# A change to a kernel

A Trainium2 kernel in Tile for eight cores. Each change is traced through the code before it is run; then its result is given, and at the end why.

## The inputs

From the reference program:

~~~python
kernel_name = 'mk_xattn_seq_d1_seqx_r2_13e2b8'
_drawn_inputs = setup_float32
def setup_float32(seed: int=0):
    np.random.seed(seed)
    _w = jnp.asarray
    def _rec_inputs():
        import jax
        import jax.numpy as jnp
        _rk = jax.random.key(0)
        x = -0.0002928 + 1 * jax.random.normal(jax.random.fold_in(_rk, 1), (8, 1024, 512), jnp.float32)
        _lenS = 1024 - jax.random.randint(jax.random.fold_in(_rk, 7), (8,), 0, max(1, 1024 // 4) + 1, jnp.int32)
        _lenS2 = 64 - jax.random.randint(jax.random.fold_in(_rk, 8), (8,), 0, max(1, 64 // 4) + 1, jnp.int32)
        _ctx_1024P = jax.random.normal(jax.random.fold_in(_rk, 11), (8, 16, 512), jnp.float32)
        _ctx_1024c = jax.random.dirichlet(jax.random.fold_in(_rk, 511), 0.3 * jnp.ones((16,), jnp.float32), (8, 64))
        _ctx_1024t = jnp.einsum('bsk,bkd->bsd', _ctx_1024c, _ctx_1024P)
        _ctx_1024t = _ctx_1024t * jax.lax.rsqrt(jnp.mean(jnp.square(_ctx_1024t)) + 1e-12) * 0.953939
        ctx_1024 = -1.39393e-06 + 0.999914 * (_ctx_1024t + 0.3 * jax.random.normal(jax.random.fold_in(_rk, 611), (8, 64, 512), jnp.float32))
        return (x, ctx_1024)
    x, ctx_1024 = _rec_inputs()
    def _L0_xattn_setup():
        import jax, jax.numpy as jnp
        import numpy as np
        D_MODEL = 512
        NUM_HEADS = 16
        D_K = D_MODEL // NUM_HEADS
        LN_EPS = 1e-05
        key = jax.random.key(0)
        ks = jax.random.split(key, 9)
        B, S = (2, 1024)
        scale = 1.0 / np.sqrt(D_MODEL)
        return {'query': jax.random.normal(ks[0], (B, S, D_MODEL), jnp.float32), 'key': jax.random.normal(ks[1], (B, S, D_MODEL), jnp.float32), 'value': jax.random.normal(ks[2], (B, S, D_MODEL), jnp.float32), 'w_q': jax.random.normal(ks[3], (D_MODEL, D_MODEL), jnp.float32) * scale, 'w_k': jax.random.normal(ks[4], (D_MODEL, D_MODEL), jnp.float32) * scale, 'w_v': jax.random.normal(ks[5], (D_MODEL, D_MODEL), jnp.float32) * scale, 'w_o': jax.random.normal(ks[6], (D_MODEL, D_MODEL), jnp.float32) * scale, 'b_o': jnp.zeros((D_MODEL,), jnp.float32), 'ln_gamma': jnp.ones((D_MODEL,), jnp.float32), 'ln_beta': jnp.zeros((D_MODEL,), jnp.float32)}
    _L0_xattn_all = _L0_xattn_setup()
    _L0_xattn_in = {k: v for k, v in _L0_xattn_all.items() if k in ('w_q', 'w_k', 'w_v', 'w_o', 'b_o', 'ln_gamma', 'ln_beta')}
    del _L0_xattn_all
    return {'x': x, 'ctx_1024': ctx_1024, 'L0_xattn_w_q': _L0_xattn_in['w_q'], 'L0_xattn_w_k': _L0_xattn_in['w_k'], 'L0_xattn_w_v': _L0_xattn_in['w_v'], 'L0_xattn_w_o': _L0_xattn_in['w_o'], 'L0_xattn_b_o': _L0_xattn_in['b_o'], 'L0_xattn_ln_gamma': _L0_xattn_in['ln_gamma'], 'L0_xattn_ln_beta': _L0_xattn_in['ln_beta']}
def setup_float32(seed=0):
    import zlib
    import numpy as np
    out = dict(_drawn_inputs(seed))
    spreads = {'L0_xattn_b_o': (0.0, 0.1),
     'L0_xattn_ln_gamma': (1.0, 0.2),
     'L0_xattn_ln_beta': (0.0, 0.1)}
    factors = {}
    for name, (base, spread) in spreads.items():
        noise = np.random.default_rng([zlib.crc32(name.encode()), seed]).standard_normal(out[name].shape)
        drawn = base * np.exp(spread * noise) if base else spread * noise
        out[name] = jnp.asarray(drawn.astype(out[name].dtype))
    for name, factor in factors.items():
        out[name] = (out[name] * factor).astype(out[name].dtype)
    return out
def setup_inputs():
    return {k: jnp.asarray(v).astype(jnp.bfloat16) for k, v in setup_float32(0).items()}
~~~

## The kernel

This version passes the check below.

~~~python
from concourse import mybir, bass
from concourse.libnrt import PhysicalAddress, get_dma_mask_from_physical, logical_to_physical_core_id
from concourse.kernels.custom_comms.mesh import tile_mesh_allgather_device
from concourse.masks import make_identity
BF = mybir.dt.bfloat16
F32 = mybir.dt.float32
ALU = mybir.AluOpType
ACTF = mybir.ActivationFunctionType
ET = mybir.EngineType
NT = 8
EARLY = (1, 4, 5)
ORDER = (1, 4, 5, 2, 3, 6, 7)
SCALE = 1.0 / (32.0 ** 0.5)
WARM = 5
WARM2 = 2
FW = 16
RC_LO, RC_HI = 1e-20, 1e20
ALL_OK = 8 * 128 * NT * 16
def input_shard_spec():
    c = ("core_a", "core_b", "hbm")
    return {"x": (c, None, None), "ctx_1024": (c, None, None)}
def kernel(tc, ins, outs):
    nc = tc.nc
    x, ctx_in, out = ins["x"], ins["ctx_1024"], outs[0]
    wq, wk, wv, wo = (ins["L0_xattn_w_" + k] for k in "qkvo")
    b_o, gam, bet = ins["L0_xattn_b_o"], ins["L0_xattn_ln_gamma"], ins["L0_xattn_ln_beta"]
    outv = out.rearrange("b (j p) d -> p b j d", p=128)
    mm = nc.tensor.matmul
    PS = bass.MemoryType.PSUM
    with (
        tc.sbuf_pool(name="const", bufs=1) as cp,
        tc.sbuf_pool(name="work", bufs=3) as wp,
        tc.tile_pool(name="tp", bufs=2, space=PS) as tpp,
        tc.tile_pool(name="mmp", bufs=2, space=PS) as mmp,
        tc.tile_pool(name="scp", bufs=2, space=PS) as scp,
        tc.tile_pool(name="avp", bufs=1, space=PS) as avp,
    ):
        cnat = cp.tile([64, 512], BF, name="cnat")
        wT = {k: cp.tile([128, 4, 512], BF, name="wT" + k) for k in "qkvo"}
        xTr = cp.tile([128, 4, 768], BF, name="xTr")
        xt = [cp.tile([128, 2, 512], BF, name=f"x{i}") for i in range(4)]
        xv = x[0].rearrange("(j p) d -> p j d", p=128)
        bb = cp.tile([128, 512], BF, name="bb")
        gb = cp.tile([128, 512], BF, name="gb")
        be = cp.tile([128, 512], BF, name="be")
        def xload(s):
            nc.scalar.dma_start(out=xt[s][:], in_=xv[:, 2 * s:2 * s + 2, :])
        xload(0)
        for k, w in (("q", wq), ("k", wk), ("v", wv), ("o", wo)):
            nc.sync.dma_start_transpose(out=wT[k][:], in_=w[:])
        nc.sync.dma_start_transpose(out=xTr[:], in_=x[0, 256:1024, :])
        nc.scalar.dma_start(out=cnat[:], in_=ctx_in[0])
        nc.scalar.dma_start(out=bb[:], in_=b_o[:].partition_broadcast(128))
        nc.scalar.dma_start(out=gb[:], in_=gam[:].partition_broadcast(128))
        nc.scalar.dma_start(out=be[:], in_=bet[:].partition_broadcast(128))
        for i in range(1, 4):
            xload(i)
        ident = cp.tile([128, 128], BF, name="ident")
        make_identity(nc, ident[:])
        nc.scalar.preload_act_table_set("natural_log_exp_and_others")
        warm = cp.tile([128, 512], BF, name="warm")
        nc.vector.memset(warm[:], 0.0)
        epst = cp.tile([128, 1], F32, name="epst")
        nc.vector.memset(epst[:], 1e-5)
        def warmup(n):
            wps = mmp.tile([128, 512], F32, tag="mm", name="wps")
            for _ in range(n):
                mm(wps[:], lhsT=warm[:, 0:128], rhs=warm[:], start=True, stop=True)
        KB = cp.tile([128, 4, 2, 2, 64], BF, name="KB")
        nc.vector.memset(KB[:], 0.0)
        VB = cp.tile([128, 8, 66], BF, name="VB")
        nc.vector.memset(VB[:], 0.0)
        nc.vector.memset(VB[0:64, :, 32:33], 1.0)
        nc.vector.memset(VB[64:128, :, 65:66], 1.0)
        cT = cp.tile([128, 4, 2, 64], BF, name="cT")
        x01 = [cp.tile([128, 4, 128], BF, name=f"xT{i}") for i in range(2)]
        xT = [t[:] for t in x01] + [xTr[:, :, i * 128:(i + 1) * 128] for i in range(6)]
        QT = [cp.tile([128, 4, 128], BF, name=f"QT{i}") for i in range(NT)]
        EE = [cp.tile([128, 8, 128], BF, name=f"E{i}") for i in range(NT)]
        cxT = [cp.tile([128, 4, 128], BF, name=f"cxT{i}") for i in range(NT)]
        DR = cp.tile([128, NT, 16], F32, name="DR")
        xb = [cp.tile([128, 512], F32, name=f"xb{j}") for j in range(NT)]
        ob = [cp.tile([128, 512], BF, name=f"ob{i}") for i in range(NT)]
        every = [cp.tile([128, 7, 512], BF, name=f"ev{i}") for i in range(NT)]
        ones = cp.tile([128, 1], BF, name="ones")
        nc.vector.memset(ones[:], 1.0)
        fmine = cp.tile([1, FW], F32, name="fmine")
        nc.vector.memset(fmine[:], 0.0)
        fall = cp.tile([1, 8, FW], F32, name="fall")
        fsum = cp.tile([1, 1], F32, name="fsum")
        fint = cp.tile([1, 1], mybir.dt.int32, name="fint")
        vcopy, acopy = nc.vector.tensor_copy, nc.scalar.copy
        def do_c():
            t = tpp.tile([128, 4, 64], BF, tag="tp", name="tpc")
            for c in range(4):
                nc.tensor.transpose(t[:, c, :], cnat[:, c * 128:(c + 1) * 128], ident[0:64, 0:64])
            vcopy(cT[:, :, 0, :], t[:])
            acopy(cT[:, :, 1, :], t[:])
        def do_K():
            kp = mmp.tile([128, 4, 64], F32, tag="mm", name="kp")
            for m in range(4):
                for c in range(4):
                    mm(kp[:, m, :], lhsT=wT["k"][:, c, m * 128:(m + 1) * 128], rhs=cT[:, c, 0, :], start=(c == 0), stop=(c == 3))
            for g in range(4):
                (vcopy if g % 2 else acopy)(KB[32 * g:32 * g + 32, :, g // 2, g % 2, :], kp[32 * g:32 * g + 32, :, :])
        def do_V():
            vp = mmp.tile([128, 8, 2, 32], F32, tag="mm", name="vp")
            for c in range(4):
                mm(vp[:], lhsT=cT[:, c, :, :], rhs=wT["v"][:, c, :], start=(c == 0), stop=(c == 3))
            vcopy(VB[0:64, :, 0:32], vp[0:64, :, 0, :])
            acopy(VB[64:128, :, 33:65], vp[64:128, :, 1, :])
        def do_A(j, eng):
            t = tpp.tile([128, 4, 128], BF, tag="tp", name="tpx")
            for c in range(4):
                nc.tensor.transpose(t[:, c, :], xt[j // 2][:, j % 2, c * 128:(c + 1) * 128], ident[:])
            eng(x01[j][:], t[:])
        def do_B(j, eng):
            p = mmp.tile([128, 4, 128], F32, tag="mm", name="qp")
            for m in range(4):
                for c in range(4):
                    mm(p[:, m, :], lhsT=wT["q"][:, c, m * 128:(m + 1) * 128], rhs=xT[j][:, c, :], start=(c == 0), stop=(c == 3))
            eng(QT[j][:], p[:])
        def do_C(j):
            for h in range(2):
                p = scp.tile([128, 4, 128], F32, tag="sc", name="sp")
                for k in range(4):
                    mm(p[:, k, :], lhsT=KB[:, 2 * h + k // 2, k % 2, :, :], rhs=QT[j][:, 2 * h + k // 2, :], start=True, stop=True)
                nc.scalar.activation(EE[j][:, 4 * h:4 * h + 4, :], p[:], ACTF.Exp, scale=SCALE)
        cxs, tpe, ops, ys, mvs, rss, zs = {}, {}, {}, {}, {}, {}, {}
        def do_D(j):
            cx = cxs[j] = wp.tile([128, 2, 8, 32], BF, name="cx")
            a = avp.tile([128, 2, 512], F32, tag="av", name="av")
            for t in range(8):
                mm(a[:, t // 4, (t % 4) * 66:(t % 4 + 1) * 66], lhsT=EE[j][:, t, :], rhs=VB[:, t, :], start=True, stop=True)
            av = a[:, :, 0:264].rearrange("p b (h d) -> p b h d", d=33)
            r = DR[:, j].rearrange("p (b h) -> p b h", b=2)
            nc.vector.reciprocal(r, av[:, :, :, 32])
            nc.vector.tensor_tensor(cx[:], av[:, :, :, 0:32], r.unsqueeze(3).to_broadcast([128, 2, 8, 32]), op=ALU.mult)
        def do_E(j, eng):
            t = tpe[j] = tpp.tile([128, 4, 128], BF, tag="tp", name="tpcx")
            cxf = cxs[j].rearrange("p b h d -> p (b h d)")
            for m in range(4):
                nc.tensor.transpose(t[:, m, :], cxf[:, m * 128:(m + 1) * 128], ident[:])
            eng(cxT[j][:], t[:])
        def do_F(j, half=None):
            if half in (0, None):
                ops[j] = mmp.tile([128, 512], F32, tag="mm", name="op")
            for m in range(4) if half is None else (0, 1) if half == 0 else (2, 3):
                mm(ops[j][:], lhsT=cxT[j][:, m, :], rhs=wT["o"][:, m, :], start=(m == 0), stop=(m == 3))
        def do_Y(j):
            y = ys[j] = wp.tile([128, 512], F32, name="y")
            nc.vector.tensor_tensor(y[:], ops[j][:], xb[j][:], op=ALU.add)
        def do_S(j):
            do_S1(j)
            do_S2(j)
        def do_S1(j):
            st = wp.tile([128, 6], F32, name="st")
            nc.vector.bn_stats(st[:], ys[j][:])
            mv = mvs[j] = wp.tile([128, 2], F32, name="mv")
            nc.vector.bn_aggr(mv[:], st[:])
        def do_S2(j):
            mv = mvs[j]
            rs = rss[j] = wp.tile([128, 1], F32, name="rs")
            nc.scalar.activation(rs[:], mv[:, 1:2], ACTF.Ln, bias=epst[:])
            nc.scalar.activation(rs[:], rs[:], ACTF.Exp, scale=-0.5)
        def do_Z1(j):
            z = zs[j] = wp.tile([128, 512], BF, name="z")
            nc.vector.tensor_scalar(z[:], ys[j][:], mvs[j][:, 0:1], rss[j][:], op0=ALU.subtract, op1=ALU.mult)
        def do_Z2(j, ge=None, ae=None, send=True):
            z = zs[j]
            (ge or nc.vector).tensor_tensor(z[:], z[:], gb[:], op=ALU.mult)
            (ae or nc.vector).tensor_tensor(ob[j][:], z[:], be[:], op=ALU.add)
            if send:
                do_send(j)
        def do_xb(j):
            nc.gpsimd.tensor_tensor(xb[j][:], xt[j // 2][:, j % 2, :], bb[:], op=ALU.add)
        do_xb(0)
        do_xb(1)
        for k, t in enumerate([wT[w][0:1, 3, 511:512] for w in "qkvo"] + [xTr[0:1, 3, 767:768]]):
            nc.gpsimd.tensor_copy(fall[:, k, 0:1], t)
        cc_cm = tc.collective(replica_groups=[list(range(8))], shared_outs=[e[:] for e in every] + [fall[:]], sems=2 * NT + 1)
        cc = cc_cm.__enter__()
        def do_send(i):
            src = ob[i][:]
            for arm in tc.SwitchCoreId([ET.Pool, ET.SP], n=256):
                r = arm.logical % 8
                lg0 = (arm.logical - r) % 128
                me = arm.pa.phys
                if r != 0:
                    tp_ = logical_to_physical_core_id(lg0, arm.node_id_4, trn_type="TRN2")
                    pa = PhysicalAddress.from_phys(tp_, arm.node_id_4)
                    mask = get_dma_mask_from_physical(me, tp_)
                    g = 0 if r in EARLY else 1
                    dst = every[i][:, ORDER.index(r)]
                    cc.remote_dma(dst, src, remote_sem=cc.sems[2 * i + g], pid=pa.pnc, routing_id=pa.rid, dma_engine_mask=mask)
                else:
                    if i == 0:
                        cc.wait_entry_barrier(synchronizes=[e[:] for e in every])
                    tot = [0, 0]
                    for q in range(1, 8):
                        sp = logical_to_physical_core_id(lg0 + q, arm.node_id_4, trn_type="TRN2")
                        tot[0 if q in EARLY else 1] += bin(get_dma_mask_from_physical(sp, me)).count("1")
                    ev = every[i]
                    nc.sync.dma_start(out=outv[:, 0, i, :], in_=src)
                    cc.wait_inc(cc.sems[2 * i], tot[0], acquire=[ev[:, 0:3]])
                    nc.sync.dma_start(out=outv[:, 1, i, :], in_=ev[:, 0])
                    nc.sync.dma_start(out=outv[:, 4:6, i, :], in_=ev[:, 1:3])
                    cc.wait_inc(cc.sems[2 * i + 1], tot[1], acquire=[ev[:, 3:7]])
                    for k in range(2):
                        nc.sync.dma_start(out=outv[:, 2 + 4 * k:4 + 4 * k, i, :], in_=ev[:, 3 + 2 * k:5 + 2 * k])
        finc = []
        def do_flag():
            drf = DR.rearrange("p j h -> p (j h)")
            ok = cp.tile([128, NT * 16], F32, name="ok")
            okc = cp.tile([128, 1], F32, name="okc")
            okb = cp.tile([128, 1], BF, name="okb")
            nc.vector.tensor_scalar(ok[:], drf, RC_HI, None, op0=ALU.is_lt)
            nc.vector.scalar_tensor_tensor(ok[:], drf, RC_LO, ok[:], op0=ALU.is_gt, op1=ALU.mult, accum_out=okc[:])
            vcopy(okb[:], okc[:])
            fp = tpp.tile([1, 1], F32, tag="tp", name="fp")
            mm(fp[:], lhsT=okb[:], rhs=ones[:], start=True, stop=True)
            vcopy(fmine[:, 0:1], fp[:])
            finc.append(cc.remote_dma_broadcast_einops(fall[:], fmine[:], remote_sem=cc.sems[2 * NT], repeat="R p f -> S p R f"))
        def do_safe():
            mine = nc.dram_tensor("safe_mine", [1024, 512], BF)
            full = nc.dram_tensor("safe_full", [8, 1024, 512], BF)
            for j in range(NT):
                for h in range(2):
                    p = scp.tile([128, 8, 64], F32, tag="sc", name="sps")
                    for m in range(2):
                        mm(p[:, 4 * m:4 * m + 4, :], lhsT=QT[j][:, 2 * h + m, :], rhs=KB[:, 2 * h + m, :, :, :], start=True, stop=True)
                    mx = wp.tile([128, 8], F32, name="mx")
                    nc.vector.tensor_reduce(mx[:], p[:], axis=mybir.AxisListType.X, op=ALU.max)
                    e = wp.tile([128, 8, 64], F32, name="y")
                    nc.vector.tensor_tensor(e[:], p[:], mx.unsqueeze(2).to_broadcast([128, 8, 64]), op=ALU.subtract)
                    eb = wp.tile([128, 512], BF, name="cx")
                    nc.scalar.activation(eb[:], e.rearrange("p h k -> p (h k)"), ACTF.Exp, scale=SCALE)
                    t = tpp.tile([128, 4, 128], BF, tag="tp", name="tpe")
                    for k in range(4):
                        nc.tensor.transpose(t[:, k, :], eb[:, k * 128:(k + 1) * 128], ident[:])
                    vcopy(EE[j][:, 4 * h:4 * h + 4, :], t[:])
                do_D(j)
                do_E(j, vcopy)
                do_F(j)
                do_Y(j)
                do_S(j)
                do_Z1(j)
                do_Z2(j, send=False)
                nc.sync.dma_start(out=mine[j * 128:(j + 1) * 128, :], in_=ob[j][:])
            tile_mesh_allgather_device(tc, full[:], mine[:], replica_groups=[list(range(8))])
            nc.sync.dma_start(out=out[:], in_=full[:])
        gp = nc.gpsimd
        with tc.manual_schedule(engines={ET.PE, ET.Activation, ET.DVE}):
            warmup(WARM)
            do_A(0, vcopy)
            do_A(1, acopy)
            do_c()
            warmup(WARM2)
            do_B(0, vcopy)
            do_B(1, acopy)
            do_K()
            do_C(0)
            do_V()
            do_C(1)
            do_xb(2)
            do_D(0)
            do_D(1)
            do_E(0, acopy)
            do_F(0)
            do_Y(0)
            do_S(0)
            do_E(1, acopy)
            do_B(2, acopy)
            do_F(1)
            do_Z1(0)
            do_Z2(0)
            do_Y(1)
            do_S(1)
            do_C(2)
            do_B(3, acopy)
            pend = [1]
            for j in range(2, NT):
                if j + 1 < NT:
                    do_xb(j + 1)
                do_D(j)
                for i in pend:
                    do_Z1(i)
                    do_Z2(i, gp, gp)
                pend = []
                if j + 1 < NT:
                    do_C(j + 1)
                if j == NT - 1:
                    do_F(j - 1, 0)
                elif j > 2:
                    do_F(j - 1)
                    do_Y(j - 1)
                    do_S1(j - 1)
                if j + 2 < NT:
                    do_B(j + 2, acopy)
                do_E(j, acopy)
                if 2 < j < NT - 1:
                    do_S2(j - 1)
                    pend = [j - 1]
            do_F(6, 1)
            do_F(7)
            do_Y(6)
            do_S(6)
            do_Y(7)
            do_S1(7)
            do_Z1(6)
            do_Z2(6)
            do_S2(7)
            do_flag()
            do_Z1(7)
            do_Z2(7)
        cc.wait_inc(cc.sems[2 * NT], finc[0], acquire=[fall[:]])
        cc_cm.__exit__(None, None, None)
        nc.vector.tensor_reduce(fsum[:], fall[:, :, 0:1].rearrange("p r f -> p (r f)"), axis=mybir.AxisListType.X, op=ALU.add)
        nc.vector.tensor_copy(fint[:], fsum[:])
        total = nc.values_load(fint[0:1, 0:1], min_val=0, max_val=ALL_OK)
        with tc.If(total != ALL_OK, preferred_fallthrough_block=False):
            do_safe()
~~~

## The check

Each version is built for the chip and then run in the instruction-level simulator with its race detector on. The run must end, and the outputs must be finite and agree with the reference within bounds. A version can fail by a data race, a semaphore race, a deadlock, NaN or inf, wrong values, a read of memory that it has not written, or a refusal by the build. The simulator fills memory that was never written with NaN and refuses most reads of bytes that still belong to an earlier tile. Tile gives a tile its slot at its first write; tiles of one tag take their slots in the order in which the code first writes them, while other ready work may be reordered; a deadlock over slots is found when the kernel is built. The race detector takes semaphore waits and drains, with what follows from them, as order. Queue order serves between TensorE's matmuls and transposes, except in the row-tile case below; on another engine it does not order a compute instruction's write after an earlier compute instruction's read, whatever the distance. It also counts as data races, when nothing orders them, two engines on one PSUM bank and 32-partition quadrant, reads included; two matmuls from different row tiles of one tiling mode into one bank and quadrant; and two Pool instructions in which different Q7 cores both read or both write the same 16 partitions, the cores being counted from each operand's start partition. A wait on an engine's compute instruction covers its earlier compute instructions. Most reads of SBUF or PSUM bytes last written under another tensor's name are refused, padding included.

## Change 1, to the kernel above

~~~diff
--- before.py
+++ after.py
@@ -44,19 +44,20 @@
         gb = cp.tile([128, 512], BF, name="gb")
         be = cp.tile([128, 512], BF, name="be")
         def xload(s):
-            nc.scalar.dma_start(out=xt[s][:], in_=xv[:, 2 * s:2 * s + 2, :])
-        xload(0)
+            nc.sync.dma_start(out=xt[s][:], in_=xv[:, 2 * s:2 * s + 2, :])
+        nc.sync.dma_start(out=xt[0][:, 0], in_=xv[:, 0])
+        nc.scalar.dma_start(out=cnat[:], in_=ctx_in[0])
         for k, w in (("q", wq), ("k", wk), ("v", wv), ("o", wo)):
             nc.sync.dma_start_transpose(out=wT[k][:], in_=w[:])
+        nc.scalar.dma_start(out=xt[0][:, 1], in_=xv[:, 1])
         nc.sync.dma_start_transpose(out=xTr[:], in_=x[0, 256:1024, :])
-        nc.scalar.dma_start(out=cnat[:], in_=ctx_in[0])
-        nc.scalar.dma_start(out=bb[:], in_=b_o[:].partition_broadcast(128))
-        nc.scalar.dma_start(out=gb[:], in_=gam[:].partition_broadcast(128))
-        nc.scalar.dma_start(out=be[:], in_=bet[:].partition_broadcast(128))
         for i in range(1, 4):
             xload(i)
         ident = cp.tile([128, 128], BF, name="ident")
         make_identity(nc, ident[:])
+        vrow = cp.tile([1, 3, 512], BF, name="vrow")
+        for i, v in enumerate((b_o, gam, bet)):
+            nc.gpsimd.dma_start(out=vrow[:, i], in_=v[:].unsqueeze(0))
         nc.scalar.preload_act_table_set("natural_log_exp_and_others")
         warm = cp.tile([128, 512], BF, name="warm")
         nc.vector.memset(warm[:], 0.0)
@@ -66,12 +67,13 @@
             wps = mmp.tile([128, 512], F32, tag="mm", name="wps")
             for _ in range(n):
                 mm(wps[:], lhsT=warm[:, 0:128], rhs=warm[:], start=True, stop=True)
-        KB = cp.tile([128, 4, 2, 2, 64], BF, name="KB")
-        nc.vector.memset(KB[:], 0.0)
-        VB = cp.tile([128, 8, 66], BF, name="VB")
-        nc.vector.memset(VB[:], 0.0)
-        nc.vector.memset(VB[0:64, :, 32:33], 1.0)
-        nc.vector.memset(VB[64:128, :, 65:66], 1.0)
+        KB = [cp.tile([128, 4, 2, 64], BF, name=f"KB{i}") for i in range(2)]
+        VB = [cp.tile([128, 4, 66], BF, name=f"VB{i}") for i in range(2)]
+        for i in range(2):
+            nc.vector.memset(KB[i][:], 0.0)
+            nc.vector.memset(VB[i][:], 0.0)
+            nc.vector.memset(VB[i][0:64, :, 32:33], 1.0)
+            nc.vector.memset(VB[i][64:128, :, 65:66], 1.0)
         cT = cp.tile([128, 4, 2, 64], BF, name="cT")
         x01 = [cp.tile([128, 4, 128], BF, name=f"xT{i}") for i in range(2)]
         xT = [t[:] for t in x01] + [xTr[:, :, i * 128:(i + 1) * 128] for i in range(6)]
@@ -84,6 +86,8 @@
         every = [cp.tile([128, 7, 512], BF, name=f"ev{i}") for i in range(NT)]
         ones = cp.tile([128, 1], BF, name="ones")
         nc.vector.memset(ones[:], 1.0)
+        orow = cp.tile([1, 128], BF, name="orow")
+        nc.vector.memset(orow[:], 1.0)
         fmine = cp.tile([1, FW], F32, name="fmine")
         nc.vector.memset(fmine[:], 0.0)
         fall = cp.tile([1, 8, FW], F32, name="fall")
@@ -102,13 +106,19 @@
                 for c in range(4):
                     mm(kp[:, m, :], lhsT=wT["k"][:, c, m * 128:(m + 1) * 128], rhs=cT[:, c, 0, :], start=(c == 0), stop=(c == 3))
             for g in range(4):
-                (vcopy if g % 2 else acopy)(KB[32 * g:32 * g + 32, :, g // 2, g % 2, :], kp[32 * g:32 * g + 32, :, :])
+                (acopy if g // 2 else vcopy)(KB[g // 2][32 * g:32 * g + 32, :, g % 2, :], kp[32 * g:32 * g + 32, :, :])
         def do_V():
             vp = mmp.tile([128, 8, 2, 32], F32, tag="mm", name="vp")
             for c in range(4):
                 mm(vp[:], lhsT=cT[:, c, :, :], rhs=wT["v"][:, c, :], start=(c == 0), stop=(c == 3))
-            vcopy(VB[0:64, :, 0:32], vp[0:64, :, 0, :])
-            acopy(VB[64:128, :, 33:65], vp[64:128, :, 1, :])
+            for i, eng in enumerate((vcopy, acopy)):
+                eng(VB[i][0:64, :, 0:32], vp[0:64, 4 * i:4 * i + 4, 0, :])
+                eng(VB[i][64:128, :, 33:65], vp[64:128, 4 * i:4 * i + 4, 1, :])
+        def do_rows():
+            for i, (t, eng) in enumerate(((bb, vcopy), (gb, acopy), (be, acopy))):
+                rp = scp.tile([128, 512], F32, tag="sc", name="rp")
+                mm(rp[:], lhsT=orow[:], rhs=vrow[:, i], start=True, stop=True)
+                eng(t[:], rp[:])
         def do_A(j, eng):
             t = tpp.tile([128, 4, 128], BF, tag="tp", name="tpx")
             for c in range(4):
@@ -124,14 +134,14 @@
             for h in range(2):
                 p = scp.tile([128, 4, 128], F32, tag="sc", name="sp")
                 for k in range(4):
-                    mm(p[:, k, :], lhsT=KB[:, 2 * h + k // 2, k % 2, :, :], rhs=QT[j][:, 2 * h + k // 2, :], start=True, stop=True)
+                    mm(p[:, k, :], lhsT=KB[k % 2][:, 2 * h + k // 2, :, :], rhs=QT[j][:, 2 * h + k // 2, :], start=True, stop=True)
                 nc.scalar.activation(EE[j][:, 4 * h:4 * h + 4, :], p[:], ACTF.Exp, scale=SCALE)
         cxs, tpe, ops, ys, mvs, rss, zs = {}, {}, {}, {}, {}, {}, {}
         def do_D(j):
             cx = cxs[j] = wp.tile([128, 2, 8, 32], BF, name="cx")
             a = avp.tile([128, 2, 512], F32, tag="av", name="av")
             for t in range(8):
-                mm(a[:, t // 4, (t % 4) * 66:(t % 4 + 1) * 66], lhsT=EE[j][:, t, :], rhs=VB[:, t, :], start=True, stop=True)
+                mm(a[:, t // 4, (t % 4) * 66:(t % 4 + 1) * 66], lhsT=EE[j][:, t, :], rhs=VB[t // 4][:, t % 4, :], start=True, stop=True)
             av = a[:, :, 0:264].rearrange("p b (h d) -> p b h d", d=33)
             r = DR[:, j].rearrange("p (b h) -> p b h", b=2)
             nc.vector.reciprocal(r, av[:, :, :, 32])
@@ -228,7 +238,8 @@
                 for h in range(2):
                     p = scp.tile([128, 8, 64], F32, tag="sc", name="sps")
                     for m in range(2):
-                        mm(p[:, 4 * m:4 * m + 4, :], lhsT=QT[j][:, 2 * h + m, :], rhs=KB[:, 2 * h + m, :, :, :], start=True, stop=True)
+                        for i in range(2):
+                            mm(p[:, 4 * m + 2 * i:4 * m + 2 * i + 2, :], lhsT=QT[j][:, 2 * h + m, :], rhs=KB[i][:, 2 * h + m, :, :], start=True, stop=True)
                     mx = wp.tile([128, 8], F32, name="mx")
                     nc.vector.tensor_reduce(mx[:], p[:], axis=mybir.AxisListType.X, op=ALU.max)
                     e = wp.tile([128, 8, 64], F32, name="y")
@@ -253,30 +264,33 @@
         with tc.manual_schedule(engines={ET.PE, ET.Activation, ET.DVE}):
             warmup(WARM)
             do_A(0, vcopy)
-            do_A(1, acopy)
             do_c()
             warmup(WARM2)
+            do_rows()
             do_B(0, vcopy)
+            do_A(1, acopy)
             do_B(1, acopy)
             do_K()
             do_C(0)
+            do_C(1)
             do_V()
-            do_C(1)
             do_xb(2)
             do_D(0)
             do_D(1)
             do_E(0, acopy)
+            do_E(1, acopy)
             do_F(0)
             do_Y(0)
-            do_S(0)
-            do_E(1, acopy)
+            do_S1(0)
             do_B(2, acopy)
+            do_S2(0)
             do_F(1)
             do_Z1(0)
             do_Z2(0)
             do_Y(1)
-            do_S(1)
+            do_S1(1)
             do_C(2)
+            do_S2(1)
             do_B(3, acopy)
             pend = [1]
             for j in range(2, NT):
@@ -289,14 +303,14 @@
                 pend = []
                 if j + 1 < NT:
                     do_C(j + 1)
+                if j + 2 < NT:
+                    do_B(j + 2, acopy)
                 if j == NT - 1:
                     do_F(j - 1, 0)
                 elif j > 2:
                     do_F(j - 1)
                     do_Y(j - 1)
                     do_S1(j - 1)
-                if j + 2 < NT:
-                    do_B(j + 2, acopy)
                 do_E(j, acopy)
                 if 2 < j < NT - 1:
                     do_S2(j - 1)
~~~

### Trace

1. The diff, hunk by hunk.
 - Loads: `xload` moves to `nc.sync`. `xt[0]` arrives as two halves, one on sync and one on scalar, and `cnat` moves up. The three broadcast DMAs into `bb`, `gb`, `be` go. A new `vrow` [1, 3, 512] is filled by three `nc.gpsimd.dma_start`.
 - `KB` and `VB` each become two tiles with memsets.
 - A new `orow` [1, 128] is set to 1.0.
 - `do_K` and `do_V` write the split tiles. A new `do_rows` uses tag `sc` and writes `bb`, `gb`, `be`.
 - `do_C`, `do_D` and `do_safe` index the split tiles.
 - Schedule: `do_rows()` is placed after `warmup(WARM2)`. `do_A(1)`, `do_C(1)`, `do_E(1)`, `do_S2` and `do_B(j + 2)` move.

2. Loads of x. Does every byte of `xt` still have a writer? `xt[0][:, 0]` takes `xv[:, 0]` and `xt[0][:, 1]` takes `xv[:, 1]`, while `range(1, 4)` covers s = 1, 2, 3, that is j = 2 to 7. All eight blocks are written ahead of `do_A` and `do_xb` in the code. The transposes all stay on the one sync stream, so no second transposing stream arises, which is the corruption the Trainium skill's DMA page warns of.

3. K split. With g = 0..3, the old write went to `KB[..., g // 2, g % 2, :]`; the new one goes to `KB[g // 2][32g:32g+32, :, g % 2, :]`.
 - g = 0: partitions 0-31, tile 0, column block 0.
 - g = 3: partitions 96-127, tile 1, block 1.
 - Reader: `KB[k % 2][:, 2 * h + k // 2, :, :]`, a [128, 2, 64] operand, takes the same bytes as the old `KB[:, m, k % 2, :, :]`.
 - Zeros come from each tile's memset.
 - In `do_safe`, m = 1, i = 1 writes heads 6 and 7 of `p`, 128 columns, which matches the old order 4m + 2i + block.
 These matmuls each have start and stop in disjoint columns, so clearing bits loses no data. The layout agrees.

4. V split. Tile i receives `vp[0:64, 4 * i:4 * i + 4, 0, :]` in columns 0-31 and parity 1 in columns 33-64. The ones sit at 32 and 65.
 - Reader t = 0 uses `VB[0][:, 0, :]`.
 - t = 5 uses `VB[1][:, 1, :]`.
 - t = 7 uses `VB[1][:, 3, :]`.
 The old tile index t equals 4i + t % 4. DVE and ScalarE both read the bank of `vp`; same-bank accesses by two engines within a tensor are serialized, so no collision is left open.

5. `do_rows` operands. `orow` is [1, 128] and `vrow[:, i]` is [1, 512], both BF and starting at partition 0. The output is 512 fp32, one bank. Each product is 1.0 times a bf16 value, so the cast back to BF is exact. With two `sc` slots, the third `rp` reuses a slot freed by the copy to `bb` or to `gb`, neither of which depends on anything later. Slots are free when `do_C(0)` comes. `vrow` rows are written by the Pool DMAs before this point. The operands are legal.

6. Who writes `bb` before its first read? The removed line was `nc.scalar.dma_start(out=bb[:], in_=b_o[:].partition_broadcast(128))`, which stood near the top. The only writer left is `eng(t[:], rp[:])` inside `do_rows`, called inside `with tc.manual_schedule(...)`. The reader is in `do_xb`: `nc.gpsimd.tensor_tensor(xb[j][:], xt[j // 2][:, j % 2, :], bb[:], op=ALU.add)`.
 The calls in code order are these:
 - `do_xb(0)` and `do_xb(1)`, directly after the definition of `do_xb` and before `cc_cm = tc.collective(...)`.
 - Later, `do_rows()` in the manual block.
 - Then `do_xb(2)`, and in the loop `do_xb(3)` to `do_xb(7)`.
 Is either of the first two calls moved? The hunks around them start at old lines 124 and 228, with the same shift of 10 lines, and nothing between them changes. So both calls stand before the only write of `bb`.

7. What follows from that order? Dependencies are tracked from the access history in code order. When `do_xb(0)` is traced, `bb` has no earlier writer, so no read-after-write edge can be made. The later `vcopy` into `bb` is instead a write after a read and must wait for these two reads. The reversed order is therefore enforced, not merely possible: on every schedule `xb[0]` and `xb[1]` take `bb` before `b_o` reaches it. `bb` has not even obtained its slot by a first write at that point. In memory these 128 x 512 bf16 bytes are unwritten, filled with NaN if the read is let through.

8. Consequence of such a read. `xb[0]` feeds `do_Y(0)`, then `do_S1(0)` and `ob[0]`, so tile 0 and tile 1 on every core would be spoilt. The `DR` flag covers only the reciprocals and would not divert to `do_safe`; and `do_safe` reads the same `xb`. For `gb` and `be` the readers are `do_Z2` only, first at `do_Z2(0)`, after `do_rows`, so those two are in order. `do_xb(2)` also comes after.

9. The moved schedule. Can an `mm` slot deadlock? After `do_F(0)` the slot is freed by `do_Y(0)`, called before `do_B(2)`; `do_F(1)` takes the slot of `do_F(0)`.
 - j = 3: `do_B(5)` then `do_F(2)`; the slot of `do_B(4)` is freed by `acopy`.
 - j = 5: `do_B(7)` then `do_F(4)`.
 - j = 7: no B, and `do_F(6, 0)` holds one slot while `do_F(7)` takes the one `do_Y(5)` freed.
 Tag `tp` goes `do_A(0)`, `do_c`, `do_A(1)`, each evacuated at once; `do_E(0)` and `do_E(1)` likewise. `do_S2(1)` after `do_C(2)` needs only `mvs[1]`, produced by `do_S1(1)`. No cycle appears.

10. Weighing. The split tiles, bias rows and slots hold up. The read of `bb` in `do_xb(0)` ahead of its only writer is certain on every schedule and is the earliest fault met. Should the build object to a read of a tile without a slot, the cause is the same; the printed lines show an unwritten read first, with NaN only as its result. The forecast is a failure by reading memory that was never written.

Verdict before the run: it reads memory that it has not written, or goes out of bounds (chance of passing: 3 in 100).

### Result

The version read memory that it had not written, or went out of bounds.

~~~text
concourse.bass_interp.WorkerFailure: Worker process crashed during simulation: 1 (exit code 1), 2 (exit code 1), 3 (exit code 1), 4 (exit code 1), 5 (exit code 1), 6 (exit code 1), 7 (exit code 1), 8 (exit code 1)
Worker 1 raised RuntimeError: Attempt to read data for sbuf tensor bb_122 (id: 16) accessed memory that's uninitialized
(The other workers' errors are in this exception's `raised`, and on stderr.)
~~~

## Trying a fix

Steps 6 and 7 found this fault. The uninitialized tensor in the message, `bb_122` (id: 16), is the tile `bb`, whose only writer is now `do_rows`. The pair `do_xb(0)`, `do_xb(1)` reads it earlier in code order, so both calls must follow `do_rows()`.

~~~diff
--- before.py
+++ after.py
@@ -185,6 +185,4 @@
         def do_xb(j):
             nc.gpsimd.tensor_tensor(xb[j][:], xt[j // 2][:, j % 2, :], bb[:], op=ALU.add)
-        do_xb(0)
-        do_xb(1)
         for k, t in enumerate([wT[w][0:1, 3, 511:512] for w in "qkvo"] + [xTr[0:1, 3, 767:768]]):
             nc.gpsimd.tensor_copy(fall[:, k, 0:1], t)
@@ -268,4 +266,6 @@
             warmup(WARM2)
             do_rows()
+            do_xb(0)
+            do_xb(1)
             do_B(0, vcopy)
             do_A(1, acopy)
~~~

Both adds now follow the `vcopy` into `bb`, so each gets a read-after-write wait, and `do_Y(0)` and `do_Y(1)` still come later. Pool work already stands in this block, as `do_xb(2)` shows; no tile, slot or semaphore is added. The guard copies into `fall` stay before the collective. What remains is a fault that the early crash hid, perhaps in the one-row matmuls or the moved schedule; the recounted slots show none, so passing is likely. Chance of passing: 88 in 100.

The patched version passed the check.

The run confirms that `xb[0]` and `xb[1]` may take `bb` once `do_rows()` stands first, and that no second fault shows in the check; the patched version was not run on a chip. The patch cures the fault. The two adds give up their place ahead of the collective and wait for the copy into `bb`, which the data needs. No part of the change is undone, and `gb` and `be` need no mending.

## Why change 1 failed

The deciding rule comes from the code's order together with Tile's dependency tracking: a read traced before any write has no producer to wait for, and the later write becomes a write after a read. Before the change, `nc.scalar.dma_start(out=bb[:], in_=b_o[:].partition_broadcast(128))` stood ahead of both calls and gave each add its producer.

The output would be wrong on a chip too (not run): `xb[0]` and `xb[1]` would hold x plus stale SBUF bytes, and `do_Y(0)` and `do_Y(1)` carry that into the output.

The trace in hindsight. Steps 6 and 7 decided it, and the result confirms them. The patched version leaves the slots and the split tiles unchanged, and its pass settles the doubts of steps 3 to 5 and 9 for the check, save for the lines in `do_safe`, which run only where `total != ALL_OK`.

To carry over. When a change moves the first write of a tile to a later place in the code, list every reader of that tile in code order, calls outside the scheduled block included, and check that each comes after the new write.
